# A change to a kernel

A Trainium2 kernel in raw Bass. Each change is traced through the code before it is run; then its result is given, and at the end why.

## The inputs

From the reference program:

~~~python
kernel_name = 'mk_flamingo_gated_d4_seqx_r8_6b1b33'
~~~

The reference program's inputs, by name, type and shape:

~~~text
x: float32 [4, 256, 256]
ctx_2048: float32 [4, 512, 256]
mask_BxS2_ik0: int32 [4, 512]
mask_BxS2_bk0: bool [4, 512]
g_xattn: float32 [4]
g_ffn: float32 [4]
L0_xattn_Wq: float32 [256, 256]
L0_xattn_bq: float32 [256]
L0_xattn_Wk: float32 [256, 256]
L0_xattn_bk: float32 [256]
L0_xattn_Wv: float32 [256, 256]
L0_xattn_bv: float32 [256]
L0_xattn_Wo: float32 [256, 256]
L0_xattn_bo: float32 [256]
L0_xattn_ln_gamma: float32 [256]
L0_xattn_ln_beta: float32 [256]
L0_xattn_residual_scale: float32 []
L0_ffn_gate_w: float32 [8, 256]
L0_ffn_w_gate: float32 [8, 256, 176]
L0_ffn_w_up: float32 [8, 256, 176]
L0_ffn_w_down: float32 [8, 176, 256]
L0_ffn_shgate_w: float32 [256]
L0_ffn_shw_gate: float32 [256, 352]
L0_ffn_shw_up: float32 [256, 352]
L0_ffn_shw_down: float32 [352, 256]
L1_ffn_router_w: float32 [256, 8]
L1_ffn_shared_gate: float32 [256, 256]
L1_ffn_shared_up: float32 [256, 256]
L1_ffn_shared_down: float32 [256, 256]
L1_ffn_w_gate: float32 [8, 256, 128]
L1_ffn_w_up: float32 [8, 256, 128]
L1_ffn_w_down: float32 [8, 128, 256]
L2_xattn_wq: float32 [256, 256]
L2_xattn_bq: float32 [256]
L2_xattn_wkv: float32 [512, 256]
L2_xattn_bkv: float32 [512]
L2_xattn_wp: float32 [256, 256]
L2_xattn_bp: float32 [256]
L2_ffn_up_weight: float32 [1024, 256]
L2_ffn_down_weight: float32 [256, 1024]
L2_ffn_up_scale: float32 [1024]
L2_ffn_down_scale: float32 [256]
L2_ffn_output_scale: float32 [1]
L3_xattn_context_lens: int32 [1]
L3_xattn_Wq: float32 [256, 256]
L3_xattn_bq: float32 [256]
L3_xattn_gq: float32 [256]
L3_xattn_Wk: float32 [256, 256]
L3_xattn_bk: float32 [256]
L3_xattn_gk: float32 [256]
L3_xattn_Wv: float32 [256, 256]
L3_xattn_bv: float32 [256]
L3_xattn_Wk_img: float32 [256, 256]
L3_xattn_bk_img: float32 [256]
L3_xattn_gk_img: float32 [256]
L3_xattn_Wv_img: float32 [256, 256]
L3_xattn_bv_img: float32 [256]
L3_xattn_Wo: float32 [256, 256]
L3_xattn_bo: float32 [256]
L3_ffn_gate_w: float32 [16, 256]
L3_ffn_w1: float32 [16, 352, 256]
L3_ffn_w2: float32 [16, 256, 176]
L3_ffn_shared_w1: float32 [704, 256]
L3_ffn_shared_w2: float32 [256, 352]
~~~

## The kernel

This version passes the check below. Parts that the changes do not touch are left out, as marked.

~~~python
from contextlib import ExitStack
import numpy as np
import concourse.bass as bass
from concourse import mybir
F32 = mybir.dt.float32
F32R = mybir.dt.float32r
I32 = mybir.dt.int32
U8 = mybir.dt.uint8
ACT = mybir.ActivationFunctionType
ALU = mybir.AluOpType
AX = mybir.AxisListType
P = 128
D = 256
KC = D // P
B = 4
S = 256
M = 512
T = B * S // P
QT = S // P
KT = M // P
NH = 16
HD = D // NH
NP = NH // 2
# ... lines 24 to 26 left out
HALF = 512
# ... lines 28 to 32 left out
LN_EPS = 1e-5
# ... lines 34 to 50 left out
def stage_steps(s, peak):
    a, r, d = s < B, peak and 1 <= s <= B, s >= 2
    plan = [(a, ("kv", s, 0)), (a, ("xt", s)), (r, ("neg", s - 1)), (a, ("kv", s, 1)), (a, ("kn", s, 0)),
            (r, ("re", s - 1, 0)), (a, ("st", s, 0)), (d, ("dt", s - 2, 0)), (r, ("re", s - 1, 1)),
            (a, ("tk", s, 0)), (d, ("dt", s - 2, 1)), (a, ("kn", s, 1)), (a, ("st", s, 1)), (a, ("q", s)),
# ... lines 56 to 65 stand in the diff
        steps.append(("sc", c, u))
        if u % 4 == 2 and u >= 4:
            steps.append(("wg", c, u // 4 - 1))
# ... lines 69 to 71 left out
def order(peak):
    steps = [("ln", 0)]
    for s in range(B + 2):
        stage = stage_steps(s, peak)
        if peak and s < B:
            stage += [("mx", s, h) for h in range(NH)]
# ... lines 78 to 84 left out
        for st in stage[lead:]:
# ... lines 86 to 92 left out
def uses(st):
    return [("k" if st[0] == "tk" else st[0], st[1], st[2], h) for h in range(2)]
def rings(blk, peak):
    turn, exchange = {}, {}
    for st in order(peak):
        if st[0] in ("tk", "tq", "re"):
# ... lines 99 to 101 left out
        elif st[0] == "dt":
            for part in range(2 if blk == 3 else 1):
                exchange[("dt", st[1], st[2], part)] = len(exchange)
        elif st[0] in ("xt", "ot", "wo"):
# ... lines 106 to 110 left out
def flamingo(nc, a, out):
    first = -(-nc.sbuf_base // 64) * 64
    top = [0]
    def at(name, offset, shape, dt=F32):
        return nc.alloc_sbuf_tensor_at(name, shape, dt, offset=first + offset)
# ... lines 116 to 125 left out
        return offset
    x = sb("x", [P, T, D])
    ctx_hi = sb("ctx_hi", [P, KC, B * M], F32R)
# ... lines 129 to 137 stand in the diff
    QREG = region(32768)
    qst = [at(f"queries{i}", QREG + i * 16384, [P, 2, NP, S], F32R) for i in range(2)]
    ff_s = at("ff_s", QREG, [P, 2, HALF])
# ... lines 141 to 148 left out
    probs = at("probs", PREG, [P, 3, 4, 2 * S])
# ... lines 150 to 152 left out
    pn = at("pn", KREG + 8192, [P, 2, M])
    pt_hi = at("pt_hi", KREG + 12288, [P, 2, KT, P], F32R)
    pt_lo = at("pt_lo", KREG + 16384, [P, 2, KT, P], F32R)
    ct_raw = at("ct_raw", PREG, [P, B, KC, M])
    bias_raw = at("bias_raw", PREG + 16384, [P, NB, D])
    w_hi = sb("w_hi", [P, 6, KC, D], F32R)
    WL = region(12288)
    w_lo = at("w_lo", WL, [P, 6, KC, D], F32R)
    w_raw = at("w_raw", WL, [P, 6, KC, D])
    w2_nat = at("w2_nat", WL + 4 * 2048, [P, 2, KC, D])
    w2_spread = at("w2_spread", WL, [P, 2, D])
    SREG = region(12288)
    stk = at("stack_k", SREG, [P, NH, 64], F32R)
    stq = at("stack_q", SREG + 4096, [P, 2, NH, 64], F32R)
    combine_t = at("combine_t", SREG, [P, B * S], F32R)
# ... lines 168 to 174 left out
    gate_raw = at("gate_raw", rt + 3008, [P, KC, 16])
    gate_hi = at("gate_hi", rt + 3136, [P, KC, 16], F32R)
    gate_lo = at("gate_lo", rt + 3264, [P, KC, 16], F32R)
    o_t = sb("o_t", [P, G, 2 * S])
# ... lines 179 to 182 left out
    xt_hi = sb("xt_hi", [P, KC, S], F32R)
    xt_lo = sb("xt_lo", [P, KC, S], F32R)
# ... lines 185 to 192 left out
    ident = ident_r[:, :].bitcast(F32)
    ident_raw = at("ident_raw", KREG, [P, P])
    w2_diag = at("w2_diag", KREG + 4096, [P, 4, P])
    negmax = sb("negmax", [P, 2, QT, NH, 2])
    g_all = sb("g_all", [P, 8])
    stat = sb("stat", [P, 8, 6])
    mv = sb("mv", [P, T, 2])
    ve = sb("ve", [P, T])
    rstd = sb("rstd", [P, T])
    half_neg = sb("half_neg", [P, T])
# ... lines 203 to 212 left out
    psum_cm = nc.psum_tensor("psum", [P, 8, 512], F32)
    ctx = ExitStack()
    psum = ctx.enter_context(psum_cm)
# ... lines 216 to 234 left out
        if (kind, blk) not in counted:
# ... lines 236 to 259 left out
    def link(eng, name, ins):
        chain[name] += 1
        ins.then_inc(sems[name], 1)
        eng.wait_ge(sems[name], chain[name])
    def then(ins, kind):
        ins.then_inc(sems[kind], 1)
    def passes(eng, dst, lhs, rhs, start=True, stop=True, groups=KC):
# ... lines 267 to 274 left out
    def attention(blk):
# ... lines 276 to 278 left out
        hi_steps = [e for e in sorted(exchange, key=exchange.get)
                    if e[0] == "xt" or e[0] == "ot"]
        two = blk == 3
        def w(eng, kind, n):
            if n > 0:
                eng.wait_ge(sems[kind], n + before_attention("pw" if kind[:2] == "pw" else kind, blk))
# ... lines 285 to 288 left out
        def place(b, i):
            bank = PROJ_BANKS[(5 * b + PROJ_USE[i]) % 3]
            half = D if i == 5 else 0
            return psum[:, bank, half:half + D]
        def full(b, i):
            return 5 * b + PROJ_USE[i] + 1
        def wait_proj_free(eng, b, i):
# ... lines 296 to 304 left out
            elif through_kn(pi):
# ... lines 306 to 313 left out
        def add_bias(eng, dst, mat, m=P, stop=True):
# ... lines 315 to 326 left out
        def stack_of(i):
            return stk[:, :, :] if i < 4 else stq[:, i - 4]
        def put_turned(eng, copy, u, src, kind):
            pairs, cols = slice(4 * u[3], 4 * u[3] + 4), slice(u[2] * P, (u[2] + 1) * P)
            src = src.rearrange("p (j c) -> p j c", c=P)
            if u[0] == "k":
                ins = copy(eng, kst[u[1] % 2][:, pairs, cols], src)
            else:
                for half in range(2):
# ... lines 336 to 342 stand in the diff
                    if (blk, mat) in BIAS:
                        last = add_bias(eng, dst[0:m], mat, m)
                return last
            def kv(b, kt):
                if b == 0 and kt == 0:
# ... lines 348 to 350 left out
                    elif blk == 2:
# ... lines 352 to 368 left out
            def xt(st):
                b = st[1]
                w(eng, "xn_done", b + 1)
                w(eng, "b_done", exchange[st])
                for c in range(KC):
                    for qt in range(QT):
                        last = eng.transpose(psum[:, 7, c * S + qt * P:c * S + (qt + 1) * P],
                                             xn[:, qt, c * P:(c + 1) * P], ident)
                then(last, "b_full")
            def q(b):
# ... lines 379 to 382 left out
                w(eng, "b_done", exchange[("xt", b)] + 1)
# ... lines 384 to 390 left out
            def turn_stacks(st):
                if st[0] == "tk":
                    w(eng, "kq_st", proj(st[1], st[2]) + 1)
                elif st[0] == "tq":
# ... lines 395 to 418 left out
            def ot(st):
# ... lines 420 to 427 left out
            def wo(st):
# ... lines 429 to 444 left out
            def scores(c, u):
                n = UNITS_OF_BATCH * c + u
                if u in (0, UNITS_OF_BATCH // 2):
                    wait_turned("re" if peak else "tq", c, u // 2)
# ... lines 449 to 451 left out
                for i in range(2):
                    kt = 2 * (part % 2) + i
                    last = eng.matmul(psum[:, n % 2, i * S:(i + 1) * S],
                                      kst[c % 2][:, h // 2, kt * P:(kt + 1) * P],
                                      qst[c % 2][:, h % 2, h // 2, :], start=True, stop=True,
                                      skip_group_check=True)
                then(last, "st_full")
            def maxima(b, h):
                if h == 0:
                    w(eng, "kn_done" if blk == 3 else "kq_st", 6 * (b + 1))
                if h in (0, NH // 2):
                    wait_turned("tq", b, h)
                for qt in range(QT):
                    n = QT * (NH * b + h) + qt
                    w(eng, "mx_done", n - 2)
                    last = eng.matmul(psum[:, PROJ_BANKS[n % 3], :],
                                      qst[b % 2][:, h % 2, h // 2, qt * P:(qt + 1) * P],
                                      kst[b % 2][:, h // 2, :], start=True, stop=True)
                    then(last, "mx_full")
            def weigh(c, part):
                g, half = divmod(part, 2)
                n = PARTS * c + part
                if half == 0:
# ... lines 475 to 479 left out
                if half == 0:
                    plan = [(0, 0, 0, True), (1, 1, 0, False)]
                elif two:
                    plan = [(2, 0, 0, False), (4, 0, S, False), (3, 1, S, False)]
                else:
                    plan = [(2, 0, 0, False), (3, 1, 0, False)]
                for at_, (slot, kt, col, first_) in enumerate(plan):
                    for j in range(4):
                        h = 4 * g + j
                        last = eng.matmul(psum[32 * j:32 * j + 32, 4, col:col + S],
                                          values[:, c % 2, slot, h * VW:h * VW + 32],
                                          probs[:, n % 3, j, kt * S:(kt + 1) * S],
                                          start=first_, stop=half == 1 and at_ == len(plan) - 1,
# ... lines 493 to 496 left out
            for st in steps:
                if st[0] == "kv":
                    kv(st[1], st[2])
                elif st[0] == "xt":
                    xt(st)
                elif st[0] == "q":
                    q(st[1])
                elif st[0] in ("tk", "tq", "re"):
# ... lines 505 to 510 stand in the diff
                    wo(st)
                elif st[0] == "sc":
                    scores(st[1], st[2])
                elif st[0] == "mx":
                    maxima(st[1], st[2])
                elif st[0] == "wg":
                    weigh(st[1], st[2])
        def act(eng):
            if two:
                for buf in range(2):
                    eng.activation(values[:, buf, 2, 0:NH * VW].rearrange("p (h c) -> p h c", c=VW)[:, :, HD],
# ... lines 522 to 543 left out
            def stack(b, i):
# ... lines 545 to 549 left out
                if i < 4:
# ... lines 551 to 553 left out
                    places = slice(0, 3, 2)
                else:
                    if b:
                        w(eng, "b_full", exchange[("re" if peak else "tq", b - 1, i - 4, 1)] + 1)
                    places = slice(0, 2)
# ... lines 559 to 568 left out
            def evacuate(c, g):
# ... lines 570 to 572 left out
                wd = 2 * S if two else S
                then(eng.activation(o_t[:, g, 0:wd], psum[:, 4, 0:wd], ACT.Copy), "o_done")
            for st in steps:
                if st[0] == "kv":
                    kv(st[1], st[2])
                elif st[0] == "q" and two:
                    for qt in range(QT):
                        square(st[1], 4 + qt)
                elif st[0] == "st":
                    stack(st[1], st[2])
                elif st[0] in ("tk", "tq", "re"):
# ... lines 584 to 587 left out
                elif st in hi_steps and blk != 2:
# ... lines 589 to 592 left out
                elif st[0] == "sc":
                    exponentials(st[1], st[2])
                elif st[0] == "ev":
                    evacuate(st[1], st[2])
        def pool_root(eng, n, src, dst, width, times=None):
            w(eng, "pw_in", n + 1)
            ins = eng.tensor_tensor(dst, src, half_neg[:, 0:width], ALU.pow)
            if times is not None:
# ... lines 601 to 610 stand in the diff
                    i = PROJ[st[2]]
                    pool_root(eng, n, rms[:, 1, i:i + 1], rms[:, 2, i:i + 1], 1, keep3[:, st[2]:st[2] + 1])
                    n += 1
                elif two and st[0] == "q":
                    for qt in range(QT):
                        i = PROJ[4 + qt]
                        pool_root(eng, n, rms[:, 1, i:i + 1], rms[:, 2, i:i + 1], 1)
                        n += 1
# ... lines 619 to 625 stand in the diff
                link(eng, "dve", ins)
            def ask_root(ins, key):
                then(ins, "pw_in")
                root_of[key] = roots[0]
                roots[0] += 1
            def quantize(src, qt, slot):
# ... lines 632 to 634 left out
                dl(eng.tensor_scalar(sc, sc, 1.0 / 127.0, 1e-8, ALU.mult, ALU.max))
                dl(eng.reciprocal(inv, sc))
                dl(eng.tensor_scalar(src, src, inv, MAGIC, ALU.mult, ALU.add))
                return eng.tensor_scalar(src, src, -MAGIC, 127.0, ALU.add, ALU.min)
            def ln(b):
# ... lines 640 to 643 left out
                for qt in range(QT):
                    last = eng.bn_stats(stat[:, qt, :], x[:, QT * b + qt, :])
                dl(last)
                for qt in range(QT):
                    last = eng.bn_aggr(mv[:, qt, :], stat[:, qt, :])
                dl(last)
                ask_root(eng.tensor_scalar(ve[:, 0:QT], mv[:, 0:QT, 1], LN_EPS, None, ALU.add), ("ln", b))
                w(eng, "pw_out", root_of[("ln", b)] + 1)
                for qt in range(QT):
                    ins = eng.tensor_scalar(xn[:, qt, :], x[:, QT * b + qt, :], mv[:, qt, 0:1],
                                            rstd[:, qt:qt + 1], ALU.subtract, ALU.mult)
# ... lines 655 to 658 left out
            def mean_square(n):
                w(eng, "ss_done", n + 1)
                ask_root(eng.tensor_scalar(rms[:, 1, n % 6:n % 6 + 1], rms[:, 0, n % 6:n % 6 + 1],
                                           1.0 / D, RMS_EPS, ALU.mult, ALU.add), n)
            def kn_step(b, i):
# ... lines 664 to 666 left out
                if two:
# ... lines 668 to 673 left out
                    ins = eng.scalar_tensor_tensor(dst, place(b, i), rms[:, 2, n % 6:n % 6 + 1],
                                                   rows[:, gain, :], ALU.mult, ALU.mult)
                else:
                    w(eng, "pj_full", full(b, i))
                    sc = 16 * (b % 2) + 2 * (i - 4)
                    dl(eng.scalar_tensor_tensor(dst, place(b, i), small[:, sc:sc + 1],
                                                w2_spread[:, 0, :], ALU.mult, ALU.mult))
                    ins = eng.tensor_tensor(dst, dst, rows[:, 0, :], ALU.add)
                then(ins, "kn_done")
            def stack(b, i):
# ... lines 684 to 693 left out
                if i < 4 and blk != 2:
                    cols = aug3[:, i, :] if two else aug0[:, KT * b + i:KT * b + i + 1]
# ... lines 696 to 706 left out
            def neg(b):
                w(eng, "mx_done", QT * NH * (b + 1))
                wd = 2 if two else 1
                for part in range(2):
                    for qt in range(QT):
                        st_ = stq[:, qt, :, 48:52].rearrange("p h (a two) -> p h a two", two=2)
# ... lines 713 to 716 left out
                        else:
                            ins = eng.tensor_tensor(dst, m, st_[:, :, 0:wd, 0].bitcast(F32), ALU.subtract)
# ... lines 719 to 722 left out
            def dt(b, qt):
                inv = small[:, 32:48]
                o = o_n[:, qt, :].rearrange("p (h c) -> p h c", c=HD)
                for part in range(2 if two else 1):
# ... lines 727 to 731 left out
                    if blk == 0:
                        again = small[:, 48:64]
                        dl(eng.tensor_tensor(again, total, inv, ALU.mult))
                        dl(eng.tensor_scalar(again, again, 1e-8, None, ALU.add))
                        dl(eng.reciprocal(again, again))
                        dl(eng.tensor_tensor(inv, inv, again, ALU.mult))
                    dst = o if part == 0 else o_tmp[:, :].rearrange("p (h c) -> p h c", c=HD)
                    spread = inv.rearrange("p (h one) -> p h one", one=1).to_broadcast([P, NH, HD])
                    then(eng.tensor_tensor(dst, got[:, :, 0:HD], spread, ALU.mult), "b_done")
                    w(eng, "b_done", e + 1)
                if two:
                    then(eng.tensor_tensor(o_n[:, qt, :], o_n[:, qt, :], o_tmp[:, :], ALU.add), "on_done")
                elif blk == 2:
                    then(quantize(o_n[:, qt, :], qt, 4 + 16 * (b % 2) + 2 * qt), "on_done")
            def exchange_lo(st):
# ... lines 747 to 752 left out
                else:
                    w(eng, "b_hi", hi_steps.index(st) + 1)
                    ins = eng.tensor_tensor(flat(lo), psum[:, 7, :], flat(hi).bitcast(F32), ALU.subtract)
                then(ins, "b_done")
            def wo(st):
# ... lines 758 to 760 left out
                if two:
                    for qt in range(QT):
                        xt_ = x[:, QT * b + qt, :]
                        ins = eng.scalar_tensor_tensor(xt_, psum[:, 7, qt * S:(qt + 1) * S], tg, xt_,
                                                       ALU.mult, ALU.add)
                    then(ins, "b_done")
                    return
                for qt in range(QT):
                    src = psum[:, 7, qt * S:(qt + 1) * S]
                    if blk == 0:
                        ins = eng.tensor_scalar(o_n[:, qt, :], src, res_scale, None, ALU.mult)
                    else:
                        sc = 4 + 16 * (b % 2) + 2 * qt
                        ins = eng.scalar_tensor_tensor(o_n[:, qt, :], src, small[:, sc:sc + 1],
                                                       w2_spread[:, 1, :], ALU.mult, ALU.mult)
                then(ins, "b_done")
                w(eng, "b_done", e + 1)
                if blk == 0:
                    eng.wait_ge(sems["d_rows0"], 32)
                    for qt in range(QT):
                        ins = eng.bn_stats(stat[:, 2 + qt, :], o_n[:, qt, :])
                    dl(ins)
                    for qt in range(QT):
                        ins = eng.bn_aggr(mv[:, 2 + qt, :], stat[:, 2 + qt, :])
                    dl(ins)
                    ask_root(eng.tensor_scalar(ve[:, 2:2 + QT], mv[:, 2:2 + QT, 1], LN_EPS, None, ALU.add),
                             ("wo", b))
                    w(eng, "pw_out", root_of[("wo", b)] + 1)
                    for qt in range(QT):
                        ins = eng.tensor_scalar(o_n[:, qt, :], o_n[:, qt, :], mv[:, 2 + qt, 0:1],
                                                rstd[:, 2 + qt:3 + qt], ALU.subtract, ALU.mult)
                    dl(ins)
                    for qt in range(QT):
                        ins = eng.tensor_tensor(o_n[:, qt, :], o_n[:, qt, :], rows[:, 0, :], ALU.mult)
                    dl(ins)
                for qt in range(QT):
                    ins = eng.tensor_tensor(o_n[:, qt, :], o_n[:, qt, :], rows[:, 1, :], ALU.add)
# ... lines 798 to 800 left out
                for qt in range(QT):
                    xt_ = x[:, QT * b + qt, :]
                    ins = eng.scalar_tensor_tensor(xt_, o_n[:, qt, :], tg, xt_, ALU.mult, ALU.add)
# ... lines 804 to 809 left out
            def maxima(b, h):
                for qt in range(QT):
# ... lines 812 to 815 left out
                    if two:
                        eng.tensor_reduce(dst[:, 0:1], bank[:, 0:IMG], AX.X, ALU.max, negate=True)
                        ins = eng.tensor_reduce(dst[:, 1:2], bank[:, IMG:M], AX.X, ALU.max, negate=True)
# ... lines 819 to 837 stand in the diff
                    for qt in range(QT):
                        mean_square(proj(st[1], 4 + qt))
                elif st[0] == "kn" and through_kn(st[2]):
                    kn_step(st[1], st[2])
                elif st[0] == "st":
                    stack(st[1], st[2])
                elif st[0] == "neg":
                    neg(st[1])
                elif st[0] in ("tk", "tq", "re"):
                    for use in uses(st)[1::2]:
                        w(eng, "b_full", exchange[use] + 1)
                        put_turned(eng, lambda e, dst, src: e.tensor_copy(dst, src), use, psum[:, 7, :],
                                   "b_done")
                elif st[0] in ("xt", "ot"):
                    exchange_lo(st)
                elif st[0] == "dt":
                    dt(st[1], st[2])
                elif st[0] == "wo":
                    wo(st)
                elif st[0] == "sc" and not peak and st[2] % 4 == 3:
                    clip(st[1], st[2] // 4)
                elif st[0] == "mx":
                    maxima(st[1], st[2])
        return pe, act, pool, dve
    def counts(f, kind):
# ... lines 863 to 867 left out
        if kind in ("f_xt", "f_hi", "f_lo"):
            return 4
        if kind in ("f_xn", "f_acc"):
            return T
        if kind in ("f_pin", "f_pout"):
# ... lines 873 to 881 left out
    def feed_forward(f):
# ... lines 883 to 891 left out
        def w(eng, kind, n):
            if isinstance(n, int) and before(kind) + n <= 0:
                return
            eng.wait_ge(sems[kind], n + before(kind))
# ... lines 896 to 905 left out
            return psum[:, t // 2, t % 2 * D:(t % 2 + 1) * D]
        def wcols(base, c0, slot):
            return lambda c: base[:, slot, c0 + c * P:c0 + (c + 1) * P]
# ... lines 909 to 914 stand in the diff
                lhs = [wcols(ff_wh, BG, slot)] + ([] if sign else [wcols(ff_wl, BG, slot)])
                then(passes(eng, psum[:, 4 + hf, :], lhs, tokens(hf)), "f_gf")
# ... lines 917 to 924 left out
            def down(n, tile, slot, hf):
# ... lines 926 to 932 left out
                for t in range(4):
                    cols = slice(t * P, (t + 1) * P)
                    last = passes(eng, acc(4 * hf + t), [lambda c: ff_hh[:, hf, cols],
                                                         lambda c: ff_hl[:, hf, cols]],
                                  rhs, start=False, stop=False, groups=1)
                then(last, "f_dd")
            def clear_sums():
# ... lines 940 to 953 stand in the diff
            w(eng, "f_lo", 4)
            if not sign:
                up(0, 0, 0)
                w(eng, "f_gl", 1)
                for t in range(T):
                    cols = slice(t * P, (t + 1) * P)
                    last = passes(eng, psum[:, 0, t * EL:(t + 1) * EL],
                                  [lambda c: ff_xh[:, c, cols], lambda c: ff_xl[:, c, cols]],
# ... lines 962 to 965 left out
                for t in range(T):
                    last = eng.transpose(psum[0:EC, 1 + t // 4, t % 4 * P:(t % 4 + 1) * P],
                                         rt_c[:, t, 0:EC], ident)
# ... lines 969 to 991 left out
        def act(eng):
# ... lines 993 to 1018 left out
            for i in range(4):
                w(eng, "f_xt", i + 1)
                hf, c = divmod(i, 2)
                then(eng.activation(ff_xh[:, c, hf * HALF:(hf + 1) * HALF], psum[:, 4 + i, :], ACT.Copy),
# ... lines 1023 to 1058 left out
            else:
                with eng.Fori(0, pairs - 1) as i:
                    step(i * 2 + 1, 1, i)
                    step(i * 2 + 2, 0, i + 1)
                step(tiles - 2, 1, pairs - 1)
# ... lines 1064 to 1073 stand in the diff
                return
            def lo(tile, slot):
                w(eng, "f_w1h", tile + 1)
                then(eng.tensor_tensor(ff_wl[:, slot, 0:2 * D], ff_raw[:, slot, 0:2 * D],
                                       ff_wh[:, slot, 0:2 * D].bitcast(F32), ALU.subtract), "f_w1r")
                w(eng, "f_w2h", tile + 1)
                then(eng.tensor_tensor(ff_wl[:, slot, 2 * D:3 * D], ff_raw[:, slot, BD:BD + D],
                                       ff_wh[:, slot, BD:BD + D].bitcast(F32), ALU.subtract), "f_w2r")
            lo(0, 0)
            if extra:
                extra()
            over_tiles(eng, lambda tile, slot, j: lo(tile, slot))
# ... lines 1086 to 1110 stand in the diff
                cols = slice(hf * HALF, (hf + 1) * HALF)
                then(eng.tensor_tensor(ff_xl[:, c, cols], psum[:, 4 + i, :], ff_xh[:, c, cols].bitcast(F32),
                                       ALU.subtract), "f_lo")
                if i == 1 and not sign:
                    w(eng, "f_gh", 1)
                    then(eng.tensor_tensor(gate_lo[:, :, :], gate_raw[:, :, :],
                                           gate_hi[:, :, :].bitcast(F32), ALU.subtract), "f_gl")
            def gated(n, hf):
                w(eng, "f_sd", n + 1)
                w(eng, "f_uf", n + 1)
                then(eng.tensor_tensor(ff_s[:, hf, :], ff_s[:, hf, :], psum[:, 6, :], ALU.mult), "f_td")
            def weighted(n, hf):
# ... lines 1123 to 1125 left out
                then(eng.tensor_tensor(ff_h[:, hf, :], ff_s[:, hf, :], psum[:, 7, :], ALU.mult), "f_hm")
            def relu(n, hf, tile, slot):
# ... lines 1128 to 1131 left out
                then(eng.tensor_scalar(ff_h[:, hf, :], psum[:, 4 + hf, :], fscale[:, slot:slot + 1], 0.0,
                                       ALU.mult, ALU.max), "f_hm")
            def half_lo(n, hf):
                w(eng, "f_hh", n + 1)
                then(eng.tensor_tensor(ff_hl[:, hf, :], ff_h[:, hf, :], ff_hh[:, hf, :].bitcast(F32),
                                       ALU.subtract), "f_hr")
            def route():
# ... lines 1139 to 1143 left out
                then(eng.tensor_tensor(p_, logits, spread(0), ALU.subtract), "f_re")
                w(eng, "f_ree", 1)
                dl(eng.tensor_reduce(rt_s[:, 1, :], p_, AX.X, ALU.add))
                dl(eng.reciprocal(rt_s[:, 2, :], rt_s[:, 1, :]))
                dl(eng.tensor_tensor(p_, p_, spread(2), ALU.mult))
# ... lines 1149 to 1156 left out
                ins = eng.tensor_tensor(rt_c[:, :, 0:E], p_, rt_o[:, :, 0:E], ALU.subtract)
                if f == 0:
                    dl(ins)
                    dl(eng.tensor_reduce(rt_s[:, 1, :], rt_c[:, :, 0:E], AX.X, ALU.add))
                    dl(eng.reciprocal(rt_s[:, 2, :], rt_s[:, 1, :]))
                    dl(eng.tensor_tensor(rt_c[:, :, 0:E], rt_c[:, :, 0:E], spread(2), ALU.mult))
                    dl(eng.tensor_scalar(rt_c[:, :, E], rt_c[:, :, E], 1.0, None, ALU.add))
                    ins = eng.reciprocal(rt_c[:, :, E], rt_c[:, :, E])
                then(ins, "f_cb")
                for i in range(2):
                    cols = slice(i * HALF, (i + 1) * HALF)
                    w(eng, "f_cth", i + 1)
                    then(eng.tensor_tensor(combine_t[32:32 + EC, cols], psum[0:EC, 1 + i, :],
                                           combine_t[0:EC, cols].bitcast(F32), ALU.subtract), "f_ctd")
            if sign:
                relu(0, 0, 0, 0)
                relu(1, 1, 0, 0)
                half_lo(0, 0)
            else:
# ... lines 1176 to 1178 left out
                gated(1, 1)
                half_lo(0, 0)
                weighted(1, 1)
# ... lines 1182 to 1193 stand in the diff
            for t in range(T):
                w(eng, "f_dd", N - 1 if t < 4 else N)
                xt_ = x[:, t, :]
                if sign:
                    dl(eng.tensor_tensor(o_n[:, t % 2, :], acc(t), rows[:, 2, :], ALU.mult))
                    ins = eng.scalar_tensor_tensor(xt_, o_n[:, t % 2, :], scal[:, 2:3], xt_, ALU.mult, ALU.add)
                else:
                    ins = eng.scalar_tensor_tensor(xt_, acc(t), g_all[:, 4 + f:5 + f], xt_, ALU.mult, ALU.add)
                then(ins, "f_acc")
            w(eng, "f_acc", T)
        def sp(eng, blocks):
# ... lines 1205 to 1212 left out
            pairs = (tiles - 2) // 2
            with eng.Fori(0, pairs) as i:
                load(i * 2 + 2, 0, i + 1)
# ... lines 1216 to 1222 stand in the diff
            wait(eng, "c_xn", b + 1)
            wait(eng, "c_lo", b)
            for c in range(KC):
                for qt in range(QT):
                    last = eng.transpose(psum[:, 3, c * S + qt * P:c * S + (qt + 1) * P],
                                         xn[:, qt, c * P:(c + 1) * P], ident)
# ... lines 1229 to 1242 left out
        def turn_p(i):
            wait(eng, "c_pn", i + 1)
            wait(eng, "c_tl", i - 1)
            for kt in range(KT):
                last = eng.transpose(psum[:, 6 + i % 2, kt * P:(kt + 1) * P],
                                     pn[:, i % 2, kt * P:(kt + 1) * P], ident)
# ... lines 1249 to 1261 left out
        for m in range(2):
            for c in range(KC):
                for r in range(2):
                    last = eng.transpose(psum[:, m, c * D + r * P:c * D + (r + 1) * P],
                                         w2_nat[:, m, r, c * P:(c + 1) * P], ident)
# ... lines 1267 to 1313 left out
    def memory_dve(eng):
        def dl(ins):
            link(eng, "dve", ins)
        def ln(b):
# ... lines 1318 to 1401 left out
    heads0, heads2, heads3 = attention(0), attention(2), attention(3)
    ff = [feed_forward(f) for f in range(4)]
# ... lines 1404 to 1408 left out
    def _(eng):
# ... lines 1410 to 1448 left out
        ff[0][4](eng, a["ff0"])
# ... lines 1450 to 1455 left out
        ff[1][4](eng, a["ff1"])
# ... lines 1457 to 1464 left out
        ff[2][4](eng, a["ff2"])
# ... lines 1466 to 1469 left out
        ff[3][4](eng, a["ff3"])
# ... lines 1471 to 1476 left out
    def _(eng):
        then(eng.memset(bias_raw[:, :, :], 0.0), "z_done")
        eng.memset(half_neg[:, :], -0.5)
        link(eng, "pool", eng.memset(values[:, :, :, :], 0.0))
        for buf in range(2):
            one = values[:, buf, 0:4, 0:NH * VW].rearrange("p s (h c) -> p s h c", c=VW)[:, :, :, HD]
            eng.memset(one, 1.0)
        eng.wait_ge(sems["d_small"], 16 * 7)
        for buf in range(2):
            mixed = values[:, buf, 4, 0:NH * VW].rearrange("p (h c) -> p h c", c=VW)[:, :, HD]
            ins = eng.tensor_copy(mixed, not_img[:, 2:3].to_broadcast([P, NH]))
        then(ins, "v_init")
        for b in range(1, B):
            eng.wait_ge(sems["ct_h"], b + 1)
# ... lines 1491 to 1497 stand in the diff
                link(eng, "pool", eng.tensor_copy(w_hi[:, m], w_raw[:, m]))
# ... lines 1499 to 1509 stand in the diff
        def w_part(m):
            eng.wait_ge(sems[f"d_w0{m}"], 16)
# ... lines 1512 to 1528 left out
        heads0[1](eng)
        ff[0][1](eng)
        memory_act(eng)
        ff[1][1](eng)
        heads2[1](eng)
        ff[2][1](eng)
        heads3[1](eng)
        ff[3][1](eng)
    @block.vector
    def _(eng):
        def w_part(n, m):
            eng.wait_ge(sems["w0_h"], n)
            then(eng.tensor_tensor(w_lo[:, m], w_raw[:, m], w_hi[:, m].bitcast(F32), ALU.subtract), "w0_l")
# ... lines 1542 to 1547 left out
        then(eng.tensor_tensor(ctx_lo[:, :, 0:M], ct_raw[:, 0], ctx_hi[:, :, 0:M].bitcast(F32), ALU.subtract),
             "ct_l0")
        eng.wait_ge(sems["bias_h"], 1)
        for r in (32, 96):
            then(eng.tensor_tensor(bias[r:r + 1], bias_raw[r:r + 1], bias[r:r + 1].bitcast(F32),
                                   ALU.subtract), "bias_l")
# ... lines 1554 to 1557 left out
        link(eng, "dve", eng.tensor_scalar(aug0[:, :], mask_i[:, :], 0.5, 1.0, ALU.is_gt, ALU.subtract))
        link(eng, "dve", eng.tensor_scalar(aug0[:, :], aug0[:, :], -FAR, None, ALU.mult))
        lens, none = small[:, 0:1], small[:, 1:2]
        link(eng, "dve", eng.tensor_copy(lens, lens_i[:, :]))
        link(eng, "dve", eng.tensor_scalar(none, lens, 0.5, None, ALU.is_lt))
        keep = small[:, 4:8]
        link(eng, "dve", eng.tensor_scalar(keep, text_at, lens, none, ALU.is_lt, ALU.max))
        link(eng, "dve", eng.tensor_scalar(keep, keep, 1.0, -FAR, ALU.subtract, ALU.mult))
# ... lines 1566 to 1569 left out
        link(eng, "dve", eng.tensor_scalar(keep3[:, :], not_img, none, None, ALU.mult))
        then(eng.tensor_scalar(keep3[:, :], keep3[:, :], -1.0, 1.0, ALU.mult, ALU.add), "aug_done")
        eng.wait_ge(sems["aug_done"], 1)
        eng.wait_ge(sems["g_tanh"], 1)
# ... lines 1574 to 1601 stand in the diff
    import concourse.bacc as bacc
    from concourse.bass_utils import run_bass_kernel_spmd
    v = {name: np.ascontiguousarray(value) for name, value in inputs.items()}
    def chunks(m):
        return m.reshape(KC, P, -1).transpose(1, 0, 2)
    def tiles_of(f, gate, up, down):
# ... lines 1608 to 1614 left out
        for t in range(n):
            cols = slice(t * P, (t + 1) * P)
            out[t, :, BG:BG + D] = chunks(gate[:, cols]).reshape(P, D)
            out[t, :, BU:BU + D] = chunks(up[:, cols]).reshape(P, D)
            out[t, :, BD:BD + D] = down[cols]
            select = (owner[None, cols] == np.arange(32)[:, None]).astype(np.float32)
# ... lines 1621 to 1626 left out
    arrays["x"] = v["x"].reshape(B * S, D)
# ... lines 1628 to 1640 left out
    arrays["ident"] = np.eye(P, dtype=np.float32)
# ... lines 1642 to 1685 left out
~~~

## The check

Each version is built for the chip and then run in the instruction-level simulator with its race detector on. The run must end, and the outputs must be finite and agree with the reference within bounds. A version can fail by a data race, a semaphore race, a deadlock, NaN or inf, wrong values, a read of memory that it has not written, or a refusal by the build. The simulator fills memory that was never written with NaN and refuses most reads of bytes that still belong to an earlier tile.

## Change 1, to the kernel above

~~~diff
--- before.py
+++ after.py
@@ -56,10 +56,11 @@
             (a, ("kn", s, 4)), (a, ("kn", s, 5)), (a, ("tk", s, 1)), (a, ("st", s, 4)), (a, ("st", s, 5)),
             (a, ("kv", s, 2)), (a, ("tq", s, 0)), (a, ("kn", s, 2)), (d, ("ot", s - 2)), (a, ("st", s, 2)),
             (a, ("tq", s, 1)), (a, ("kv", s, 3)), (a, ("tk", s, 2)), (d, ("wo", s - 2)), (a, ("kn", s, 3)),
-            (a, ("st", s, 3)), (s + 1 < B, ("ln", s + 1)), (a, ("tk", s, 3))]
+            (a, ("st", s, 3)), (s + 1 < B, ("ln", s + 1)), (a, ("tk", s, 3)),
+            (s == B, ("early",))]
     return [st for there, st in plan if there]
 COST = {"kv": 2.0, "xt": 0.8, "neg": 0.5, "re": 1.8, "kn": 0.3, "st": 0.6, "tk": 1.7, "q": 1.5, "dt": 1.0,
-        "ot": 0.8, "tq": 1.8, "ln": 0.8, "wo": 1.2, "mx": 1.25}
+        "ot": 0.8, "tq": 1.8, "ln": 0.8, "wo": 1.2, "mx": 1.25, "early": 4.0}
 def head_steps(c):
     steps = []
     for u in range(UNITS_OF_BATCH):
@@ -129,9 +130,9 @@
     ctx_lo = sb("ctx_lo", [P, KC, B * M], F32R)
     KREG = region(32768)
     kst = [at(f"keys{i}", KREG + i * 16384, [P, NP, M], F32R) for i in range(2)]
-    ff_xh = at("ff_xh", KREG, [P, KC, B * S], F32R)
-    ff_xl = at("ff_xl", KREG + 8192, [P, KC, B * S], F32R)
-    ff_xn = at("ff_xn", KREG + 16384, [P, T, D])
+    ff_xn = at("ff_xn", KREG, [P, T, D])
+    ff_xh = at("ff_xh", KREG + 8192, [P, KC, B * S], F32R)
+    ff_xl = at("ff_xl", KREG + 16384, [P, KC, B * S], F32R)
     cn_raw = at("cn_raw", KREG + 24576, [P, 2, KT, D])
     mask_u8 = at("mask_u8", KREG, [P, B, M], U8)
     mask_row = at("mask_row", KREG + 2048, [P, M], F32R)
@@ -336,7 +337,7 @@
                     rows_ = slice(64 * half, 64 * half + 64)
                     ins = copy(eng, qst[u[1] % 2][rows_, half, pairs, cols], src[rows_])
             then(ins, kind)
-        def pe(eng):
+        def pe(eng, early):
             def project(mats, dst, mm_lhs):
                 for mat, m in mats:
                     last = passes(eng, dst[0:m], mm_lhs(m), parts(mat), stop=False)
@@ -505,6 +506,8 @@
                     turn_stacks(st)
                 elif st[0] == "dt":
                     dt(st[1], st[2])
+                    if st[1:] == (B - 1, QT - 1):
+                        early(eng)
                 elif st[0] == "ot":
                     ot(st)
                 elif st[0] == "wo":
@@ -601,10 +604,12 @@
                 link(eng, "pool", ins)
                 ins = eng.tensor_tensor(dst, dst, times, ALU.mult)
             then(ins, "pw_out")
-        def pool(eng):
+        def pool(eng, early):
             n = 0
             for st in steps:
-                if st[0] == "ln":
+                if st[0] == "early":
+                    early(eng)
+                elif st[0] == "ln":
                     pool_root(eng, n, ve[:, 0:QT], rstd[:, 0:QT], QT)
                     n += 1
                 elif two and st[0] == "kv":
@@ -619,7 +624,7 @@
                 elif blk == 0 and st[0] == "wo":
                     pool_root(eng, n, ve[:, 2:2 + QT], rstd[:, 2:2 + QT], QT)
                     n += 1
-        def dve(eng):
+        def dve(eng, early):
             roots = [0]
             root_of = {}
             def dl(ins):
@@ -819,19 +824,24 @@
                     else:
                         ins = eng.tensor_reduce(dst[:, 0:1], bank, AX.X, ALU.max, negate=True)
                     then(ins, "mx_done")
-            eng.memset(stk[:, :, 48:64].bitcast(F32), 0.0)
-            dl(eng.memset(stq[:, :, :, 48:64].bitcast(F32), 0.0))
-            if blk == 2:
-                eng.memset(stk[:, :, 48:50].bitcast(F32), 1.0)
-            dl(eng.memset(stq[:, :, :, 52:53].bitcast(F32), 1.0))
-            for half in range(2):
-                for buf in range(2):
-                    r = 64 * (1 - half)
-                    ins = eng.memset(qst[buf][r:r + 64, half].bitcast(F32), 0.0)
-            dl(ins)
+            def prepare():
+                eng.memset(stk[:, :, 48:64].bitcast(F32), 0.0)
+                dl(eng.memset(stq[:, :, :, 48:64].bitcast(F32), 0.0))
+                if blk == 2:
+                    eng.memset(stk[:, :, 48:50].bitcast(F32), 1.0)
+                dl(eng.memset(stq[:, :, :, 52:53].bitcast(F32), 1.0))
+                for half in range(2):
+                    for buf in range(2):
+                        r = 64 * (1 - half)
+                        ins = eng.memset(qst[buf][r:r + 64, half].bitcast(F32), 0.0)
+                dl(ins)
             for st in steps:
                 if st[0] == "ln":
                     ln(st[1])
+                    if st[1] == 0:
+                        prepare()
+                elif st[0] == "early":
+                    early(eng)
                 elif st[0] == "kv" and two:
                     mean_square(proj(st[1], st[2]))
                 elif st[0] == "q" and two:
@@ -909,6 +919,35 @@
         def tokens(hf):
             return [lambda c: ff_xh[:, c, hf * HALF:(hf + 1) * HALF],
                     lambda c: ff_xl[:, c, hf * HALF:(hf + 1) * HALF]]
+        FIRST = (0, 6, T)
+        def turn_tokens(eng, hf):
+            for c in range(KC):
+                for t in range(4):
+                    if c == 0:
+                        w(eng, "f_xn", 4 * hf + t + 1)
+                    last = eng.transpose(psum[:, 4 + 2 * hf + c, t * P:(t + 1) * P],
+                                         ff_xn[:, 4 * hf + t, c * P:(c + 1) * P], ident)
+                then(last, "f_xt")
+        def roots(eng, i):
+            w(eng, "f_pin", i + 1)
+            tiles_ = slice(FIRST[i], FIRST[i + 1])
+            then(eng.tensor_tensor(rstd[:, tiles_], ve[:, tiles_], half_neg[:, tiles_], ALU.pow), "f_pout")
+        def normalize(eng, i):
+            tiles_ = range(FIRST[i], FIRST[i + 1])
+            for t in tiles_:
+                last = eng.bn_stats(stat[:, t, :], x[:, t, :])
+            link(eng, "dve", last)
+            for t in tiles_:
+                last = eng.bn_aggr(mv[:, t, :], stat[:, t, :])
+            link(eng, "dve", last)
+            cols = slice(FIRST[i], FIRST[i + 1])
+            then(eng.tensor_scalar(ve[:, cols], mv[:, cols, 1], LN_EPS, None, ALU.add), "f_pin")
+            w(eng, "f_pout", i + 1)
+            for t in tiles_:
+                then(eng.tensor_scalar(ff_xn[:, t, :], x[:, t, :], mv[:, t, 0:1], rstd[:, t:t + 1],
+                                       ALU.subtract, ALU.mult), "f_xn")
+            w(eng, "f_xn", FIRST[i + 1])
+        early = (lambda eng: turn_tokens(eng, 0), lambda eng: roots(eng, 0), lambda eng: normalize(eng, 0))
         def pe(eng):
             def gate(n, slot, hf):
                 w(eng, "f_hm" if sign else "f_sd", n - 1)
@@ -940,14 +979,7 @@
                 for bank in range(4):
                     eng.matmul(psum[:, bank, :], zeros, ff_xh[:, 0, 0:HALF], start=True, stop=False,
                                skip_group_check=True)
-            for hf in range(2):
-                for c in range(KC):
-                    for t in range(4):
-                        if c == 0:
-                            w(eng, "f_xn", 4 * hf + t + 1)
-                        last = eng.transpose(psum[:, 4 + 2 * hf + c, t * P:(t + 1) * P],
-                                             ff_xn[:, 4 * hf + t, c * P:(c + 1) * P], ident)
-                    then(last, "f_xt")
+            turn_tokens(eng, 1)
             w(eng, "f_lo", 2)
             w(eng, "f_w1h" if sign else "f_w1r", 1)
             gate(0, 0, 0)
@@ -1064,10 +1096,7 @@
                 step(tiles - 1, 0, pairs, more=False)
             half_hi(N - 1, 1)
         def pool(eng, extra=None):
-            for i in range(2):
-                w(eng, "f_pin", i + 1)
-                then(eng.tensor_tensor(rstd[:, 4 * i:4 * i + 4], ve[:, 4 * i:4 * i + 4], half_neg[:, 0:4],
-                                       ALU.pow), "f_pout")
+            roots(eng, 1)
             if sign:
                 if extra:
                     extra()
@@ -1086,25 +1115,12 @@
         def dve(eng):
             def dl(ins):
                 link(eng, "dve", ins)
+            normalize(eng, 1)
             if not sign:
                 eng.memset(combine_t[0:64, :].bitcast(F32), 0.0)
                 eng.memset(rt_w[:, :, E:24], -1.0)
                 if f:
                     eng.memset(rt_c[:, :, E:E + 1], 1.0)
-            for i in range(2):
-                for t in range(4 * i, 4 * i + 4):
-                    last = eng.bn_stats(stat[:, t, :], x[:, t, :])
-                dl(last)
-                for t in range(4 * i, 4 * i + 4):
-                    last = eng.bn_aggr(mv[:, t, :], stat[:, t, :])
-                dl(last)
-                then(eng.tensor_scalar(ve[:, 4 * i:4 * i + 4], mv[:, 4 * i:4 * i + 4, 1], LN_EPS, None,
-                                       ALU.add), "f_pin")
-            for i in range(2):
-                w(eng, "f_pout", i + 1)
-                for t in range(4 * i, 4 * i + 4):
-                    then(eng.tensor_scalar(ff_xn[:, t, :], x[:, t, :], mv[:, t, 0:1], rstd[:, t:t + 1],
-                                           ALU.subtract, ALU.mult), "f_xn")
             for i in range(4):
                 w(eng, "f_hi", i + 1)
                 hf, c = divmod(i, 2)
@@ -1182,12 +1198,11 @@
             def step(tile, slot, j):
                 for hf in range(2):
                     n = tile * 2 + hf
+                    half_lo(n - 1, 1 - hf)
                     if sign:
                         relu(n, hf, tile, slot)
-                        half_lo(n - 1, 1 - hf)
                     else:
                         gated(n, hf)
-                        half_lo(n - 1, 1 - hf)
                         weighted(n, hf)
             over_tiles(eng, step)
             half_lo(N - 1, 1)
@@ -1216,7 +1231,7 @@
                 load(i * 2 + 3, 1, i + 1)
             if tiles % 2:
                 load(tiles - 1, 0, tiles // 2)
-        return pe, act, pool, dve, sp
+        return pe, act, pool, dve, sp, early
     def memory_pe(eng):
         eng.wait_ge(sems["f_acc"], T)
         def turn_x(b):
@@ -1491,7 +1506,7 @@
             cols = slice(b * M, (b + 1) * M)
             then(eng.tensor_tensor(ctx_lo[:, :, cols], ct_raw[:, b], ctx_hi[:, :, cols].bitcast(F32),
                                    ALU.subtract), "ct_l")
-        heads0[2](eng)
+        heads0[2](eng, ff[0][5][1])
         def split(mats, ready, done):
             for i, m in enumerate(mats):
                 ready(i, m)
@@ -1499,11 +1514,12 @@
                 then(eng.tensor_tensor(w_lo[:, m], w_raw[:, m], w_hi[:, m].bitcast(F32), ALU.subtract), done)
         ff[0][2](eng, extra=lambda: split((WK, WV), lambda i, m: eng.wait_ge(sems["d_w2"], 32), "w2_l"))
         memory_pool(eng)
+        ff[1][5][1](eng)
         ff[1][2](eng)
-        heads2[2](eng)
+        heads2[2](eng, ff[2][5][1])
         ff[2][2](eng, extra=lambda: split((WK, WKI, WV, WVI, WQ, WO),
                                           lambda i, m: eng.wait_ge(sems[f"d_w3{m}"], 16), "w3_l"))
-        heads3[2](eng)
+        heads3[2](eng, ff[3][5][1])
         ff[3][2](eng)
     @block.scalar
     def _(eng):
@@ -1574,28 +1590,30 @@
         link(eng, "dve", eng.tensor_scalar(scal[:, 0:1], scal[:, 0:1], 0.0, 0.3, ALU.max, ALU.min))
         link(eng, "dve", eng.tensor_tensor(scal[:, 2:3], scal[:, 1:2], g_all[:, 6:7], ALU.mult))
         eng.wait_ge(sems["d_x0"], 16)
-        heads0[3](eng)
+        heads0[3](eng, ff[0][5][2])
         ff[0][3](eng)
         memory_dve(eng)
+        ff[1][5][2](eng)
         ff[1][3](eng)
         eng.wait_ge(sems["d_rows2"], 32)
-        heads2[3](eng)
+        heads2[3](eng, ff[2][5][2])
         eng.wait_ge(sems["d_down"], 16)
         ff[2][3](eng)
         eng.wait_ge(sems["d_rows3"], 64)
-        heads3[3](eng)
+        heads3[3](eng, ff[3][5][2])
         ff[3][3](eng)
     @block.tensor
     def _(eng):
         eng.wait_ge(sems["d_small"], 16 * 7)
         eng.wait_ge(sems["ones_done"], 3)
-        heads0[0](eng)
+        heads0[0](eng, ff[0][5][0])
         ff[0][0](eng)
         memory_pe(eng)
+        ff[1][5][0](eng)
         ff[1][0](eng)
-        heads2[0](eng)
+        heads2[0](eng, ff[2][5][0])
         ff[2][0](eng)
-        heads3[0](eng)
+        heads3[0](eng, ff[3][5][0])
         ff[3][0](eng)
     ctx.close()
 def kernel(**inputs):
~~~

### Trace

1. Diff, in order:
 - `stage_steps`: adds `("early",)` at the end of stage `s == B` (4). `COST` gets an entry for it.
 - KREG layout: `ff_xn` moves to offset 0, `ff_xh` to 8192, `ff_xl` to 16384.
 - attention `pe`: takes `early` and calls it after `dt(3, 1)`.
 - attention `pool` and `dve`: call `early` at the new step.
 - attention `dve`: the memsets of `stk`, `stq`, `qst` become `prepare()`, run after `ln(0)`.
 - feed_forward: `turn_tokens` (banks 4..7, `f_xn`, `f_xt`), `roots` (`f_pin`, `f_pout`), `normalize` (`stat`, `mv`, `ve`, `ff_xn`), with `FIRST = (0, 6, T)`.
 - ff `pe`, `pool`, `dve`: keep only the second part. The `combine_t`, `rt_w`, `rt_c` memsets now follow `normalize(eng, 1)`.
 - ff `step`: `half_lo(n - 1, 1 - hf)` moves ahead of `relu`/`gated`.
 - Call sites pass the early functions. ff[1] calls them after the memory block.

2. Sizes. `ff_xn` is 8·256·4 = 8192 bytes, and `ff_xh` and `ff_xl` are 2·1024·4 = 8192 each. The ranges are 0..8192, 8192..16384 and 16384..24576. They are disjoint and stay below `cn_raw` at 24576, so no space is added.

3. Does early `ff_xn` overwrite live keys? Offset 0..8192 lies in `kst[0]`. By batch parity, batch 3 uses `kst[1]` at 16384, and `kst[0]` was last used for batch 2. DVE runs `dt(2, *)`, `ot(2)` and `wo(2)` before `early`. Those consume PE results derived from batch 2's weighted sums, which come after its scores and maxima in PE order. TensorE matmuls complete in program order, so the `kst[0]` reads have finished. `ff_xh` and `ff_xl` are written only in the ff body; `ff_xl` touches `kst[1]`, but ACT needs `f_xt` first, which PE raises after `dt(3, 1)`. This overlap closes.

4. PE side. `turn_tokens(eng, 0)` writes banks 4 and 5 and waits `f_xn` 1..4. Tiles 0..3 are in the early group of six, so the wait can be met. Bank 4 held the attention sums; PE transposes `o_t` for `dt(3, 1)` only after ACT's copy, by dataflow. The exact wait is left out. `turn_tokens(eng, 1)` waits `f_xn` 5..8 and writes banks 6 and 7. Tiles 4 and 5 come from the early group, 6 and 7 from the second. The counts agree: `f_xn` 6+2 = 8 = T, `f_xt` 4, `f_pin` and `f_pout` 2 each.

5. Pool and the shared small buffers. The early root writes `rstd[:, 0:6]`. In block 0, `wo(3)` later rewrites `stat`, `mv`, `ve`, `rstd` at 2..3. `normalize` ends with `w(eng, "f_xn", FIRST[i + 1])`, so its reads have completed first. Pool meets `early` at the same place in `steps` as DVE does, after `wo(2)`'s root and before `wo(3)`'s. `half_neg` is [P, 8], so the slice 6:8 is inside it. No deadlock arises.

6. `prepare()` after `ln(0)`. ACT may now begin before the memsets. They touch stack columns 48..63 and the opposite partition half of `qst`, while `put_turned` writes `rows_` of the matching half. DVE's own `stack` and `tq` steps come after `prepare`, whose last `dl` waits. The body of ACT `stack` is left out in part; the printed places 0 and 2, or 0 and 1, fit columns below 48 if places are 16 wide. No failure shows.

7. `half_lo(n - 1)` before `gated(n)`: it waits `f_hh` n, raised by ACT from `f_hm` n, which the previous `weighted` or `relu` has raised. For n = 2 that is `weighted(1, 1)`, issued before the loop. ACT's step body is left out; the printed lines show no cycle.

8. Who wrote x before `normalize` reads it? In block 3, `wo(b)` with `two` does
 `ins = eng.scalar_tensor_tensor(xt_, psum[:, 7, qt * S:(qt + 1) * S], tg, xt_, ...)`
 for tiles 2b and 2b+1, then `then(ins, "b_done")` and `return`. DVE makes no wait after these writes.

9. What waits separated writer and reader before? The removed ff code read tiles 0..3 first (batches 0 and 1), then `dl(last)` waited for a later DVE instruction, and only then were tiles 4..7 read. That `dl` covered `wo(3)`'s writes of tiles 6 and 7. The memsets also stood in front.

10. The new order at the end of block 3. Stage 5 ends with `wo(3)`: tile 6 written, tile 7 written, `b_done`, return. Next comes `ff[3][3](eng)`, whose first action is `normalize(eng, 1)`. Its first instructions are `eng.bn_stats(stat[:, 6, :], x[:, 6, :])` and the same for tile 7. The first `link` comes after both reads. One DVE instruction lies between write and read of each tile, and there is no wait.

11. Same question for the early call. In stage 4 the plan has `wo(2)` (tiles 4, 5), then `early`, the `a` steps being absent. `normalize(eng, 0)` issues `bn_stats` for tiles 0..5 with its first wait after tile 5. Steps woven between are head steps, score steps among them; DVE acts on them only when `not peak`. Tiles 4 and 5 therefore appear to be read without a wait too, if block 3 runs with `peak`; the `peak` assignment is left out.

12. Does DVE queue order close it? The Trainium skill's VectorE page states that the DRAIN does not make a same-engine read-after-write safe, and that the compiler treats such a pair as needing a semaphore. It also reports that one intervening op removed the stale reads it measured, but that is a timing result and no ordering. The kernel follows the strict rule elsewhere: `dl` between `bn_stats` and `bn_aggr`, `w(eng, "b_done", e + 1)` after its own write in `dt`, and `w(eng, "f_acc", T)` after the last x update. Nothing of that kind stands between `wo(3)` and `normalize(eng, 1)`.

13. Blocks 0 and 2: the tail of `wo` (lines 804 to 809) is left out, so whether it waits cannot be told. ff[1] is preceded by `memory_dve`, largely left out. Block 3 is fully printed at the deciding lines.

14. Weighing. Layout, counts and PSUM hand-over hold. The fault is the unordered DVE read of `x` tiles 6 and 7 (and 4 and 5 in the early part) after `wo`'s write, present on every schedule. The race detector is expected to report it before any value is compared. The doubt is whether the detector treats spaced same-engine accesses as ordered. The forecast is a data race.

Verdict before the run: it fails with a data race (chance of passing: 24 in 100).

### Result

The version failed with a data race.

~~~text
RaceCondition: Single-core race (core 0)
READ(x_49) without proper synchronization with prior op WRITE(x_49) which is DVE instruction #1642, but this READ is only synchronized with DVE instructions through #1641.
Prior Instruction I-5748 : DVE TensorScalarPtr wait:S[b_full]>=150 out=[dt.float32@x_49_set+1024:[[2048, 128], [1, 256]]] in=[dt.float32@psum_set+3584:[[4096, 128], [1, 256]], dt.float32@g_all_110_set+3:[[8, 128], [1, 1]], dt.float32@x_49_set+1024:[[2048, 128], [1, 256]]] op0=AluOpType.mult reverse0=False op1=AluOpType.add reverse1=False apply_transpose=False is_tensor_scalar_addr=False is_scalar_tensor_tensor=True is_tensor_tensor_scan=False negate_second_output=False 
Current Instruction I-5754 : DVE BNStats out=[dt.float32@stat_111_set+24:[[48, 128], [1, 6]]] in=[dt.float32@x_49_set+1024:[[2048, 128], [1, 256]]] 
~~~

## Trying a fix

Step 11 found it: x_49+1024 is tile 4, written by block 3's `wo(2)` (I-5748, g_all+3, DVE #1642) and read by early `bn_stats` (I-5754, stat+24), synchronized only through #1641. Waiting inside `wo` also cures step 10's read of tiles 6 and 7.

~~~diff
--- before.py
+++ after.py
@@ -770,4 +770,5 @@
                                                        ALU.mult, ALU.add)
                     then(ins, "b_done")
+                    w(eng, "b_done", e + 1)
                     return
                 for qt in range(QT):
~~~

The wait counts the increment on the second write of each `wo`, so both tiles are complete before either `normalize` reads them. The other branch already waits for `e + 1` after the same increment, and no count changes. Bank 7 exchanges are serialized by `b_done`, so a deadlock is unlikely. The remaining risk is a later fault in block 3 or `ff[3]`; blocks 0 and 2 likely wait in their left-out tail. A pass is favoured. Chance of passing: 84 in 100.

The patched version passed the check.

The pass confirms that the added wait cures the reported read; the patched version was not run on a chip. It holds DVE after all four block 3 `wo` calls, though the early and second `normalize` need it only after `wo(2)` and `wo(3)`. The forecast's view of blocks 0 and 2 is a guess at left-out lines. No run tested the other hunks alone.

## Why change 1 failed

The rule that decides the case comes from the message: a DVE read of an earlier DVE write needs synchronization (a wait or an explicit drain), and queue order is not enough. Before the change, `wo(2)`'s tiles were read only in the feed-forward body, after the own-increment waits of `dt(3, 0)` and `dt(3, 1)`.

On a chip the harm is unclear. The Trainium skill's VectorE page says DRAIN does not make same-engine read-after-write safe. It also measured that one intervening DVE op removed the stale reads, and here five intervene. Not run on a chip.

The trace in hindsight. Steps 8 to 12 decided it, and they hold. The trace put the `wo(3)` pair, tiles 6 and 7, first; the message reports the earlier `wo(2)` pair, which step 11 held only with "appear to be read", since the `peak` assignment is left out. The result settles that no wait lies between them, and that the detector does not accept spaced DVE instructions as ordered. The failing run stopped before the `wo(3)` pair; in the patched version the same added wait covers it. Steps 4 and 6 leaned on left-out lines, as did step 7 for ACT's step body, and step 13 left blocks 0 and 2 open. The patched version passed with nothing added there.

To carry over. When a consumer is moved up behind a write on the same Vector queue, check that a wait on an increment of that write, of a later Vector compute instruction, or of another engine that has itself waited for one of these, or an explicit drain, stands before the first read, and list which later wait or `link` used to provide it.
